# A change to a kernel

A Trainium2 kernel in raw Bass. Each change is traced through the code before it is run; then its result is given, and at the end why.

## The inputs

From the reference program:

~~~python
kernel_name = 'mk_sandwich_d1_jaxref_r8_51b853'
_drawn_inputs = setup_inputs
def setup_inputs(seed: int=0):
    np.random.seed(seed)
    _w = jnp.asarray
    def _L0_attn_setup():
        import jax, jax.numpy as jnp
        import numpy as np
        import math
        D_MODEL = 128
        NUM_HEADS = 16
        D_HEAD = D_MODEL // NUM_HEADS
        BATCH = 4
        SEQ = 256
        def _trunc_normal(key, shape, sd):
            return sd * jax.random.truncated_normal(key, -3.0, 3.0, shape, dtype=jnp.float32)
        key = jax.random.key(seed)
        kx, kq, kk, kv, ko = jax.random.split(key, 5)
        sd = (2.0 / (NUM_HEADS * D_HEAD + D_MODEL)) ** 0.5
        x = jax.random.normal(kx, (BATCH, SEQ, D_MODEL), dtype=jnp.float32)
        WQ = _trunc_normal(kq, (NUM_HEADS, D_HEAD, D_MODEL), sd)
        WK = _trunc_normal(kk, (NUM_HEADS, D_HEAD, D_MODEL), sd)
        WV = _trunc_normal(kv, (NUM_HEADS, D_HEAD, D_MODEL), sd)
        WO = _trunc_normal(ko, (NUM_HEADS, D_MODEL, D_HEAD), sd)
        return {'x': x, 'WQ': WQ, 'WK': WK, 'WV': WV, 'WO': WO}
    _L0_attn_in = _L0_attn_setup()
    def _L0_ffn_setup():
        import jax, jax.numpy as jnp
        import numpy as np
        E, D, F = (8, 128, 512)
        B, S = (4, 256)
        def _layernorm(x, g, b, eps=1e-05):
            mu = jnp.mean(x, axis=-1, keepdims=True)
            var = jnp.var(x, axis=-1, keepdims=True)
            return (x - mu) * jax.lax.rsqrt(var + eps) * g + b
        key = jax.random.key(seed)
        ks = jax.random.split(key, 5)
        return {'input_features': jax.random.normal(ks[0], (B, S, D), jnp.float32), 'centroids': jax.random.normal(ks[1], (E, D), jnp.float32) * 0.1, 'ln_g': jnp.ones((E, D), jnp.float32), 'ln_b': jnp.zeros((E, D), jnp.float32), 'w1': jax.random.normal(ks[2], (E, F, D), jnp.float32) * (1.0 / np.sqrt(D).astype(np.float32)), 'b1': jnp.zeros((E, F), jnp.float32), 'w2': jax.random.normal(ks[3], (E, D, F), jnp.float32) * (1.0 / np.sqrt(F).astype(np.float32)), 'b2': jnp.zeros((E, D), jnp.float32)}
    _L0_ffn_in = _L0_ffn_setup()
    _d = {'L0_attn_x': _L0_attn_in['x'], 'L0_attn_WQ': _L0_attn_in['WQ'], 'L0_attn_WK': _L0_attn_in['WK'], 'L0_attn_WV': _L0_attn_in['WV'], 'L0_attn_WO': _L0_attn_in['WO'], 'L0_ffn_centroids': _L0_ffn_in['centroids'], 'L0_ffn_ln_g': _L0_ffn_in['ln_g'], 'L0_ffn_ln_b': _L0_ffn_in['ln_b'], 'L0_ffn_w1': _L0_ffn_in['w1'], 'L0_ffn_b1': _L0_ffn_in['b1'], 'L0_ffn_w2': _L0_ffn_in['w2'], 'L0_ffn_b2': _L0_ffn_in['b2']}
    _x0 = _d['L0_attn_x']
    _d['L0_attn_x'] = jax.random.normal(jax.random.fold_in(jax.random.key(seed), 1), (16, 256, 128), dtype=_x0.dtype)
    del _x0
    return _d
def setup_inputs(seed=0):
    import zlib
    import numpy as np
    out = dict(_drawn_inputs(seed))
    spreads = {'L0_ffn_ln_g': (1.0, 0.2),
     'L0_ffn_ln_b': (0.0, 0.368),
     'L0_ffn_b1': (0.0, 0.375),
     'L0_ffn_b2': (0.0, 0.271)}
    factors = {}
    for name, (base, spread) in spreads.items():
        noise = np.random.default_rng([zlib.crc32(name.encode()), seed]).standard_normal(out[name].shape)
        drawn = base * np.exp(spread * noise) if base else spread * noise
        out[name] = jnp.asarray(drawn.astype(out[name].dtype))
    for name, factor in factors.items():
        out[name] = (out[name] * factor).astype(out[name].dtype)
    return out
~~~

## The kernel

This version passes the check below. Parts that the changes do not touch are left out, as marked.

~~~python
from contextlib import ExitStack
import numpy as np
import concourse.bass as bass
from concourse import mybir
ALU = mybir.AluOpType
ACT = mybir.ActivationFunctionType
AX_X = mybir.AxisListType.X
F32 = mybir.dt.float32
BF16 = mybir.dt.bfloat16
I32 = mybir.dt.int32
U32 = mybir.dt.uint32
P = 128
EPS = 1e-5
NEG = -1e30
class Nth:
    def __init__(self, k):
        self.k = k
    def plus(self, n):
        return Nth(self.k + n)
    def times(self, a, b=0):
        return a * self.k + b
    def turns(self, ring, a, b=0):
        return a * (self.k // ring) + b
    def slot(self, ring):
        return self.k % ring
    def follows(self, n):
        return self.k >= n
    def pick(self, table, width=1, step=1, b=0):
        at = self.times(step, b)
        return table[:, at:at + width]
def sandwich_kernel(nc, x, attn_w, w1x, w2t, b2, cent_t, out):
    B, SEQ, D = x.shape
    NH = 16
    DH = D // NH
    E = w1x.shape[0]
    F = w2t.shape[1] // E
    NT = B * SEQ // P
    FC = F // P
    FX = F + 2 + FC
    assert w1x.shape[2] == FX
    NG = NH // 4
    SCALE = float(DH) ** -0.5
    ST = NT + E - 1
    TOK, GATE, EPSV, BIAS, RSTD, GAIN = range(D, D + 6)
    ROW = D + 6
    CAP = (NT + 1) * P
    BASE = P * P
    assert (E - 1) * (NT + 1) + NT - P <= 2 * P
    assert D == P and SEQ == 2 * P and B % 2 == 0
    RING = 3
    UB, XR, OR, WR, ZR = 3, 14, 4, 4, 4
    LEAD = 4
    LOADS = 4
    NPAIR = 6
    SHIFT = P - 2
    xs_dram = nc.dram_tensor("xs_rows", (E * CAP + P, ROW), F32, kind="Internal").ap()
    qk_dram = nc.dram_tensor("qk_parts", (RING, 2, 3, DH, NH, SEQ), BF16, kind="Internal").ap()
    with ExitStack() as ctx:
        def sb(name, shape, dt=F32):
            return ctx.enter_context(nc.sbuf_tensor(name, shape, dt))
        def ps(name, shape, dt=F32):
            return ctx.enter_context(nc.psum_tensor(name, shape, dt))
        def sem(name):
            return ctx.enter_context(nc.semaphore(name))
# ... lines 65 to 70 left out
        identb = sb("identb", [P, P], BF16)
        causal = sb("causal", [P, 4, P], BF16)
        before = sb("before", [P, P])
# ... lines 74 to 86 left out
        xnT = sb("xnT", [P, RING, SEQ])
        qkp = sb("qkp", [P, RING, 6, SEQ], BF16)
        res1 = sb("res1", [P, 2, SEQ])
        aug = sb("aug", [P, 2 * RING * NH * SEQ], BF16)
        augv = aug[:, :].rearrange("p (s r h t) -> p s r h t", s=2, r=RING, h=NH)
        qaug, kaug = augv[:, 0], augv[:, 1]
        nmf = sb("nmf", [P, RING, NH, 2])
        nmp = sb("nmp", [P, RING, 2, 2, 16], BF16)
        nmT = sb("nmT", [32, RING, 2, P], BF16)
        vaug = sb("vaug", [P, RING, 2, NH, 32])
        p0 = sb("p0", [P, 2, 4, SEQ])
# ... lines 98 to 100 left out
        on = sb("on", [P, 2, NH, DH])
# ... lines 102 to 156 left out
        nh, nT, hs, zb, zf, zn, zo = carve(vaug, (2, D), (2, P), (2, FC, P), (2, D), (ZR, D), (2, D), (OR, D))
# ... lines 158 to 162 left out
        S = ps("S", [P, 2, 512])
        ST0 = ps("ST0", [P, 4, SEQ])
        ST1 = ps("ST1", [P, 4, P])
        O = ps("O", [P, 2, SEQ])
        MA = ps("MA", [P, 512])
        MB = ps("MB", [P, 512])
        names = ("w_attn w_cent w_ffn x_in x_next x_rest qzero kone ids_r consts pmem vmem vones "
                 "st_x agg_x ve_x rs_x nb_x xn_r xnT_r xnT_d qk_r hi_d r1_d mid_d parts_d "
                 "v_r v_d s_r red nm_hi nm_d shT_r sh_d st0_r st1_r exp0 exp1 sel0 sel1 pv o_ev "
                 "otr_r rden_d on_d onT_r onT_d y_r y_d "
                 "ln_st ln_ag ln_ve ln_rs x2_d fT_r wo_st wo_ag wo_d cm_r cm_d am_d fT_d ar_r ar_d blank "
                 "ln_sh chosen ex_d al_p al_d run_d pw_d pf_d pos_d total_r tl ends_d rt pads "
# ... lines 175 to 177 left out
        aug_in = [sem(f"aug_in{p}") for p in range(RING)]
        sh_in = [sem(f"sh_in{h}") for h in (0, 1)]
# ... lines 180 to 183 left out
        STATS = [(0, 2), (2, 2 * RING), (2 * RING, 4 * RING), (4 * RING, NT // 2 + 2 * RING), (NT // 2 + 2 * RING, NT)]
        block = ctx.enter_context(nc.Block())
        LAST = B - 1
        def x_row(b, t):
            return x_all[:, b.times(2, t), 0:D]
        def x_field(b, n, width=1):
            field = x_all[:, b.times(2):b.times(2) + 2, n:n + width]
            return field if width > 1 else field.rearrange("p t o -> p (t o)")
        def part(p, c):
            return qkp[:, p, c:6 - c:5 - 2 * c, :]
        def vgroups(p):
            return vaug[:, p].rearrange("p t (a o j) n -> p (t a) o j n", o=2, j=4)
        NA = FC // 2
        def hidden(p, c):
            if c < NA:
                return S[:, p, c * P:(c + 1) * P]
            return ST0[:, 2 * p:2 * p + 2].rearrange("p a n -> p (a n)")[:, (c - NA) * P:(c - NA + 1) * P]
        def iterations(eng, step):
            for i in range(B + 4):
                step(Nth(i))
        def tiles(eng, step):
            for k in range(-3, ST + 5):
                step(Nth(k))
        def tile(t, stage):
            n = t.plus(stage)
            return n if 0 <= n.k < ST else None
        def column(t, n):
            return w1s[:, t.slot(WR), F + n:F + n + 1]
        def load(engine, table, lo, hi, top):
            _, values = nc.values_load_multi_w_load_instructions(
                table[0:1, lo:hi], engines=[engine], min_val=0, max_val=top,
                skip_runtime_bounds_check_because="whole numbers of at least 0, clamped from above where they are made")
            return dict(zip(range(lo, hi), values))
        def experts(engine, lo):
            return load(engine, eidx, lo, min(lo + LOADS, ST), E - 1)
        def at(i, stage):
            b = i.plus(stage)
            return b if 0 <= b.k <= LAST else None
        def pad(eng, engine, lo, hi):
            for e, end in load(engine, ends, lo, hi, E * CAP - P).items():
                eng.dma_start(xs_dram[bass.ds(end, P), :], fill[:, :]).then_inc(s["pads"], 16)
        @block.sync
        def _(sp):
            xv = x.rearrange("b (t p) d -> p (b t) d", p=P)
            sp.dma_start(x_all[:, 0:2, 0:D], xv[:, 0:2, :]).then_inc(s["x_in"], 16)
            sp.dma_start(wat[:, :, :], attn_w.rearrange("k p n -> p k n")).then_inc(s["w_attn"], 16)
            sp.dma_start(x_all[:, 2:2 * RING, 0:D], xv[:, 2:2 * RING, :]).then_inc(s["x_next"], 16)
            sp.dma_start(x_all[:, 2 * RING:NT, 0:D], xv[:, 2 * RING:NT, :]).then_inc(s["x_rest"], 16)
            def parts_out(b):
                p = b.slot(RING)
                sp.wait_ge(s["parts_d"], b.times(1, 1))
                if b.follows(RING):
                    sp.wait_ge(aug_in[p], b.turns(RING, 96))
                sp.dma_start(qk_dram[p].rearrange("s c d h t -> (d h) (s c) t"), qkp[:, p]).then_inc(qk_w[p], 16)
            def parts_in(b):
                p = b.slot(RING)
                sp.wait_ge(qk_w[p], b.turns(RING, 16, 16))
                if b.follows(RING):
                    sp.wait_ge(s["st1_r"], b.times(NG, -NG * (RING - 1)))
                row = 0
                for n in (3, 2, 1):
                    rows = n * DH
                    sp.dma_start(qaug[row:row + rows, p], qk_dram[p, 0, 0:n].rearrange("c d h t -> (c d) h t"))\
                        .then_inc(aug_in[p], 16)
                    sp.dma_start(kaug[row:row + rows, p], qk_dram[p, 1, 3 - n:3].rearrange("c d h t -> (c d) h t"))\
                        .then_inc(aug_in[p], 16)
                    row += rows
            def shift(b, half):
                p = b.slot(RING)
                sp.wait_ge(s["sh_d"], b.times(2, half + 1))
                if b.follows(RING):
                    sp.wait_ge(s["st1_r"], b.times(NG, -NG * (RING - 1)))
                sp.dma_start(qaug[SHIFT:P, p, 8 * half:8 * half + 8].rearrange("c h (q t) -> c (h q) t", t=P),
                             nmT[:, p, half]).then_inc(sh_in[half], 16)
            parts_out(Nth(0))
            sp.wait_ge(s["qzero"], 1)
            sp.wait_ge(s["kone"], 1)
            parts_in(Nth(0))
            parts_out(Nth(1))
            sp.wait_ge(s["qzero"], 3)
            sp.wait_ge(s["kone"], 3)
            parts_in(Nth(1))
            shift(Nth(0), 0)
# ... lines 267 to 334 left out
            def power_x(n):
                lo, hi = STATS[n]
                pool.wait_ge(s["ve_x"], n + 1)
                g.tensor_tensor(rsx[:, lo:hi], vex[:, lo:hi], mhalf[:, lo:hi], op=ALU.pow).then_inc(s["rs_x"], 1)
# ... lines 339 to 377 left out
            g.tensor_copy(identb[:, :], ident[:, :]).then_inc(s["consts"], 1)
# ... lines 379 to 395 left out
                g.tensor_copy(table[:, :], by[:, :]).then_inc(s["consts"], 1)
# ... lines 397 to 440 left out
            def tile_step(t):
                if n := tile(t, -2):
                    power_z(n)
                if n := tile(t, -5):
                    leave(n)
            tiles(pool, tile_step)
        @block.scalar
        def _(act):
# ... lines 449 to 455 left out
            def high(b):
                p = b.slot(RING)
                act.wait_ge(s["qk_r"], b.times(1, 1))
                if b.follows(RING):
                    act.wait_ge(qk_w[p], b.turns(RING, 16))
                a.activation(part(p, 0), MB[:, :].rearrange("p (s t) -> p s t", s=2), ACT.Copy).then_inc(s["hi_d"], 1)
            def middle(b):
                p = b.slot(RING)
                act.wait_ge(s["r1_d"], b.times(1, 1))
                a.activation(part(p, 1), res1[:, :, :], ACT.Copy).then_inc(s["mid_d"], 1)
            def shift_out(b, half):
                act.wait_ge(s["shT_r"], b.times(2, half + 1))
                if b.follows(RING):
                    act.wait_ge(sh_in[half], b.times(16, 16 * (1 - RING)))
                p = b.slot(RING)
                a.activation(nmT[:, p, half], (MA, MB)[half][:, 0:P // 2].bitcast(BF16)[0:32, 0:P], ACT.Copy).then_inc(s["sh_d"], 1)
            def v_out(b):
                p = b.slot(RING)
                act.wait_ge(s["v_r"], b.times(1, 1))
                if b.follows(RING):
                    act.wait_ge(s["pv"], b.times(NG, NG * (1 - RING)))
                else:
                    act.wait_ge(s["vones"], p + 1)
                src = MB[:, 0:SEQ].rearrange("p (g o j d) -> p g o j d", o=2, j=4, d=DH)
                for odd in (0, 1):
                    last = a.activation(vgroups(p)[:, :, odd, :, 16 * odd:16 * odd + DH], src[:, :, odd], ACT.Copy)
                last.then_inc(s["v_d"], 1)
            def exp_near(i, gr):
                act.wait_ge(s["st0_r"], i.times(NG, gr + 1))
                if i.k > 0 or gr >= 2:
                    act.wait_ge(s["pv"], i.times(NG, gr - 1))
                a.activation(p0[:, gr % 2], ST0[:, :, :], ACT.Exp, scale=SCALE).then_inc(s["exp0"], 1)
            def exp_far(i, gr):
                act.wait_ge(s["st1_r"], i.times(NG, gr + 1))
                a.activation(p1[:, gr % 2], ST1[:, :, :], ACT.Exp, scale=SCALE).then_inc(s["exp1"], 1)
            def o_out(i):
                act.wait_ge(s["pv"], i.times(NG, NG))
                if i.follows(1):
                    act.wait_ge(s["otr_r"], i.times(1))
                a.activation(oT[:, :, :], O[:, :, :], ACT.Copy).then_inc(s["o_ev"], 1)
            def onT_out(i):
                act.wait_ge(s["onT_r"], i.times(1, 1))
                if i.follows(1):
                    act.wait_ge(s["y_r"], i.times(1))
                a.activation(onT[:, :], MA[:, 0:SEQ], ACT.Copy).then_inc(s["onT_d"], 1)
            def y_out(i):
                act.wait_ge(s["y_r"], i.times(1, 1))
                if i.follows(RING):
                    act.wait_ge(s["x2_d"], i.times(1, 1 - RING))
                a.activation(yb[:, i.slot(RING)], MA[:, 0:SEQ].rearrange("p (t d) -> p t d", t=2), ACT.Copy).then_inc(s["y_d"], 1)
            def fT_out(i):
                act.wait_ge(s["fT_r"], i.times(1, 1))
                if i.follows(1):
                    act.wait_ge(s["ar_r"], i.times(1))
                a.activation(fT[:, :, :], MA[:, 0:SEQ].rearrange("p (t n) -> p t n", t=2), ACT.Copy).then_inc(s["fT_d"], 1)
# ... lines 511 to 517 left out
            def exp_negative(i):
                act.wait_ge(s["am_d"], i.times(1, 1))
                a.activation(i.pick(eneg, 2, 2), i.pick(amaxr, 2, 2), ACT.Exp, scale=-1.0).then_inc(s["ex_d"], 1)
            def normalise_x(b):
                n = next(n for n, (lo, hi) in enumerate(STATS) if lo <= 2 * b.k < hi)
                act.wait_ge(s["nb_x"], n - 1)
                act.wait_ge(s["xnT_r"], b.times(1, 1 - RING))
                for t in (0, 1):
                    src = x_row(b, t)
                    last = a.activation(xn[:, b.slot(RING), t], src, ACT.Identity, scale=b.pick(rsx, 1, 2, t),
                                        bias=b.pick(nbx, 1, 2, t))
                last.then_inc(s["xn_r"], 1)
# ... lines 530 to 627 left out
        def _(pe):
            mm = nc.tensor.matmul
            m_free = [[], []]
            def take_m(k):
                for name, value in m_free[k]:
                    pe.wait_ge(s[name], value)
            def transpose_x(b):
                take_m(0)
                pe.wait_ge(s["xn_r"], b.times(1, 1))
                for t in (0, 1):
                    last = nc.tensor.transpose(MA[:, t * P:(t + 1) * P], xn[:, b.slot(RING), t], ident[:, :])
                last.then_inc(s["xnT_r"], 1)
                m_free[0] = [("xnT_d", b.times(1, 1))]
            def project_qk(b):
                take_m(1)
                pe.wait_ge(s["xnT_d"], b.times(1, 1))
                for w in (0, 1):
                    last = mm(MB[:, w * SEQ:(w + 1) * SEQ], wat[:, w], xnT[:, b.slot(RING)], start=True, stop=True)
                last.then_inc(s["qk_r"], 1)
                m_free[1] = [("hi_d", b.times(1, 1)), ("r1_d", b.times(1, 1))]
            def project_v(b):
                take_m(1)
                for t in (0, 1):
                    last = mm(MB[:, t * P:(t + 1) * P], xnT[:, b.slot(RING), t * P:(t + 1) * P], wat[:, 2],
                              start=True, stop=True)
                last.then_inc(s["v_r"], 1)
                m_free[1] = [("v_d", b.times(1, 1))]
            def transpose_shift(b, half):
                take_m(half)
                pe.wait_ge(s["nm_d"], b.times(2, half + 1))
                nc.tensor.transpose((MA, MB)[half][:, 0:P // 2].bitcast(BF16)[0:32, 0:P],
                                    nmp[:, b.slot(RING), half].rearrange("p c r -> p (c r)"), identb[:, :]).then_inc(s["shT_r"], 1)
                m_free[half] = [("sh_d", b.times(2, half + 1))]
            def scores_by_query(b, gr, u):
                p = b.slot(RING)
                n = 3 * gr + u
                if n == 0:
                    pe.wait_ge(aug_in[p], b.turns(RING, 96, 96))
                if b.k > 0 or n >= 2:
                    pe.wait_ge(s["red"], b.times(12, n - 1))
                bank = S[:, n % 2]
                q, k = qaug[0:SHIFT, p], kaug[0:SHIFT, p]
                if u == 0:
                    mm(bank, identb[:, :], causal[:, :, :], start=True, stop=False)
                    for j in range(4):
                        h = 4 * gr + j
                        last = mm(bank[:, j * P:(j + 1) * P], q[:, h, 0:P], k[:, h, 0:P], start=False, stop=(j == 3))
                else:
                    mm(bank.rearrange("p (j c n) -> p j c n", j=2, c=2)[:, :, 1], identb[:, :], causal[:, 0:2],
                       start=True, stop=False)
                    for j in range(2):
                        h = 4 * gr + 2 * (u - 1) + j
                        for kb in (0, 1):
                            last = mm(bank[:, j * SEQ + kb * P:j * SEQ + (kb + 1) * P], q[:, h, P:SEQ],
                                      k[:, h, kb * P:(kb + 1) * P], start=False, stop=(j == 1 and kb == 1))
                last.then_inc(s["s_r"], 1)
            def scores_near(i, gr):
                p = i.slot(RING)
                if gr % 2 == 0:
                    pe.wait_ge(sh_in[gr // 2], i.times(16, 16))
                if i.k > 0 or gr > 0:
                    pe.wait_ge(s["exp0"], i.times(NG, gr))
                for j in range(4):
                    h = 4 * gr + j
                    last = mm(ST0[:, j], kaug[:, p, h, 0:P], qaug[:, p, h], start=True, stop=True)
                last.then_inc(s["st0_r"], 1)
            def scores_far(i, gr):
                p = i.slot(RING)
                if i.k > 0 or gr > 0:
                    pe.wait_ge(s["exp1"], i.times(NG, gr))
                for j in range(4):
                    h = 4 * gr + j
                    last = mm(ST1[:, j], kaug[:, p, h, P:SEQ], qaug[:, p, h, P:SEQ], start=True, stop=True)
                last.then_inc(s["st1_r"], 1)
            def weigh_values(i, gr):
                p, odd = i.slot(RING), gr % 2
                if gr == 0:
                    pe.wait_ge(s["v_d"], i.times(1, 1))
                if i.k > 0 and gr == 0:
                    pe.wait_ge(s["o_ev"], i.times(1))
                pe.wait_ge(s["sel0"], i.times(NG, gr + 1))
                for j in range(4):
                    mm(O[32 * j:32 * j + 32, gr // 2, :], vaug[:, p, 0, 4 * gr + j], p0[:, odd, j],
                       start=not odd, stop=False)
                pe.wait_ge(s["sel1"], i.times(NG, gr + 1))
                for j in range(4):
                    last = mm(O[32 * j:32 * j + 32, gr // 2, P:SEQ], vaug[:, p, 1, 4 * gr + j], p1[:, odd, j],
                              start=False, stop=bool(odd))
                last.then_inc(s["pv"], 1)
            def transpose_o(i):
                take_m(1)
                pe.wait_ge(s["o_ev"], i.times(1, 1))
                for qb in (0, 1):
                    for half in (0, 1):
                        at = 2 * qb + half
                        last = nc.tensor.transpose(MB[:, at * P:(at + 1) * P], oT[:, half, qb * P:(qb + 1) * P], ident[:, :])
                last.then_inc(s["otr_r"], 1)
                m_free[1] = [("on_d", i.times(1, 1))]
            def transpose_on(i):
                take_m(0)
                pe.wait_ge(s["on_d"], i.times(1, 1))
                for qb in (0, 1):
                    last = nc.tensor.transpose(MA[:, qb * P:(qb + 1) * P], on[:, qb].rearrange("p h v -> p (h v)"), ident[:, :])
                last.then_inc(s["onT_r"], 1)
                m_free[0] = [("onT_d", i.times(1, 1))]
            def project_o(i):
                take_m(0)
                if i.k == 0:
                    pe.wait_ge(s["wo_d"], 1)
                for qb in (0, 1):
                    last = mm(MA[:, qb * P:(qb + 1) * P], onT[:, qb * P:(qb + 1) * P], wo[:, :], start=True, stop=True)
                last.then_inc(s["y_r"], 1)
                m_free[0] = [("y_d", i.times(1, 1))]
            def transpose_f(i):
                take_m(0)
                pe.wait_ge(s["x2_d"], i.times(1, 1))
                for t in (0, 1):
                    last = nc.tensor.transpose(MA[:, t * P:(t + 1) * P], x_row(i, t), ident[:, :])
                last.then_inc(s["fT_r"], 1)
                m_free[0] = [("fT_d", i.times(1, 1))]
            def centroid_sums():
                take_m(1)
                pe.wait_ge(s["w_cent"], 16)
                mm(MB[:, 0:E], ones[:, :], cent[:, :], start=True, stop=True).then_inc(s["cm_r"], 1)
                m_free[1] = [("cm_d", 1)]
            def affinities_and_ranks(n, ln, last):
                take_m(1)
                if ln:
                    pe.wait_ge(s["fT_d"], ln.times(1, 1))
                    for t in (0, 1):
                        ins = mm(MB[:, t * E:(t + 1) * E], fT[:, t], centc[:, :], start=True, stop=True)
                if last:
                    pe.wait_ge(s["run_d"], last.times(2, 2))
                    rank_m = MB[:, 2 * E:4 * E].rearrange("p (t e) -> p t e", e=E)
                    mm(rank_m, beforeb[:, :], last.pick(hot, 2, 2), start=True, stop=False)
                    ins = mm(rank_m, onesb[:, :], last.pick(run, 2, 2), start=False, stop=True)
                ins.then_inc(s["ar_r"], 1)
                m_free[1] = [("ar_d", n.times(1, 1))]
            pe.wait_ge(s["consts"], 2)
            pe.wait_ge(s["w_attn"], 16)
            for n in (0, 1):
                transpose_x(Nth(n))
# ... lines 770 to 772 left out
            transpose_x(Nth(2))
            pe.wait_ge(s["consts"], 6)
            for gr in range(NG):
                for u in range(3):
                    scores_by_query(Nth(0), gr, u)
                if gr == 1:
                    transpose_shift(Nth(0), 0)
                if gr == 2:
                    project_qk(Nth(2))
            def step(i):
                t, new, nxt, old, l2, ln, last = (at(i, n) for n in (0, 3, 1, -1, -2, -3, -4))
                for gr in range(NG):
                    if t:
                        scores_near(t, gr)
                    if nxt:
                        scores_by_query(nxt, gr, 0)
                    if gr == 0 and l2:
                        project_o(l2)
                    if gr == 1 and i.k == 1:
                        centroid_sums()
                    if gr == 1 and (ln or last):
                        affinities_and_ranks(i.plus(-3), ln, last)
                    if gr == 2 and nxt:
                        transpose_shift(nxt, 0)
                    if gr == 2 and new:
                        project_qk(new)
                    if gr == 3 and old:
                        transpose_on(old)
                    if t:
                        scores_far(t, gr)
                    if gr == 1 and new:
                        transpose_x(new)
                    if nxt:
                        scores_by_query(nxt, gr, 1)
                    if gr == 0 and t:
                        transpose_shift(t, 1)
                    if gr == 0 and old:
                        weigh_values(old, 3)
                    if gr == 0 and ln:
                        transpose_f(ln)
                    if gr > 0 and t:
                        weigh_values(t, gr - 1)
                    if gr == 1 and old:
                        transpose_o(old)
                    if nxt:
                        scores_by_query(nxt, gr, 2)
                    if gr == 3 and nxt:
                        project_v(nxt)
            iterations(pe, step)
            take_m(0)
            mm(MA[:, 0:E], onesb[:, :], run[:, NT], start=True, stop=True).then_inc(s["total_r"], 1)
            pe.wait_ge(s["rt"], 1)
            pe.wait_ge(s["w_ffn"], 16 * (E + 1))
            kept = {}
            def enter(t):
# ... lines 828 to 865 left out
        def _(dve):
            v = nc.vector
            def ones_of_values(p):
                v.memset(vgroups(p)[:, :, 0, :, DH:DH + 1], 1.0)
                v.memset(vgroups(p)[:, :, 1, :, 16 + DH:17 + DH], 1.0).then_inc(s["vones"], 1)
            def x_stats(n, k=None):
                lo, hi = STATS[n]
                if k is not None:
                    lo, hi = lo + k, min(lo + k + 1, hi)
                for t in range(lo, hi):
                    ins = v.bn_stats(stx[:, t], x_all[:, t, 0:D])
                    if t == STATS[n][1] - 1:
                        ins.then_inc(s["st_x"], 1)
            def x_variance(n):
                lo, hi = STATS[n]
                dve.wait_ge(s["st_x"], n + 1)
                for t in range(lo, hi):
                    last = v.bn_aggr(mvx[:, t], stx[:, t])
                last.then_inc(s["agg_x"], 1)
                dve.wait_ge(s["agg_x"], n + 1)
                v.tensor_scalar_add(vex[:, lo:hi], mvx[:, lo:hi, 1], EPS).then_inc(s["ve_x"], 1)
            v.memset(qaug[:, 0].bitcast(F32), 0.0).then_inc(s["qzero"], 1)
            dve.wait_ge(s["x_in"], 16)
            x_stats(0)
            x_variance(0)
            def x_bias(n):
                lo, hi = STATS[n]
                dve.wait_ge(s["rs_x"], n + 1)
                v.scalar_tensor_tensor(out=nbx[:, lo:hi], in0=mvx[:, lo:hi, 0], scalar=-1.0, in1=rsx[:, lo:hi],
                                       op0=ALU.mult, op1=ALU.mult).then_inc(s["nb_x"], 1)
            def normalise_x(b):
                p = b.slot(RING)
                for t in (0, 1):
                    src = x_row(b, t)
                    last = v.tensor_scalar(xn[:, p, t], src, b.pick(mvx, 1, 2, t)[:, :, 0], b.pick(rsx, 1, 2, t),
                                           ALU.subtract, ALU.mult)
                last.then_inc(s["xn_r"], 1)
            def residue(b):
                dve.wait_ge(s["hi_d"], b.times(1, 1))
                if b.follows(1):
                    dve.wait_ge(s["parts_d"], b.times(1))
                v.tensor_tensor(res1[:, :, :], MB[:, :].rearrange("p (s t) -> p s t", s=2), part(b.slot(RING), 0),
                                ALU.subtract).then_inc(s["r1_d"], 1)
            def maxima(b, gr, u):
                p = b.slot(RING)
                n = 3 * gr + u
                dve.wait_ge(s["s_r"], b.times(12, n + 1))
                if u == 0:
                    dst, k = nmf[:, p, 4 * gr:4 * gr + 4, 0], 4
                else:
                    dst, k = nmf[:, p, 4 * gr + 2 * (u - 1):4 * gr + 2 * u, 1], 2
                v.tensor_reduce(dst, S[:, n % 2].rearrange("p (j n) -> p j n", j=k), op=ALU.max, axis=AX_X,
                                negate=True).then_inc(s["red"], 1)
            def maxima_and_stats(i, b, gr, u):
                maxima(b, gr, u)
                if i.k < 2:
                    x_stats(i.k + 3, 3 * gr + u)
            def shift_parts(b, half):
                p = b.slot(RING)
                src = nmf[:, p, 8 * half:8 * half + 8].rearrange("p h q -> p (h q)")
                dve.wait_ge(s["red"], b.times(12, 6 * half + 6))
                if b.follows(RING):
                    dve.wait_ge(s["shT_r"], b.times(2, half + 1 - 2 * RING))
                v.tensor_copy(nmp[:, p, half, 0], src).then_inc(s["nm_hi"], 1)
                dve.wait_ge(s["nm_hi"], b.times(2, half + 1))
                v.tensor_tensor(nmp[:, p, half, 1], src, nmp[:, p, half, 0], ALU.subtract).then_inc(s["nm_d"], 1)
            def divide(i):
                mo = MB[:, :].rearrange("p (h n) -> p h n", n=16)
                dve.wait_ge(s["otr_r"], i.times(1, 1))
                v.reciprocal(rden[:, :], mo[:, :, DH]).then_inc(s["rden_d"], 1)
                dve.wait_ge(s["rden_d"], i.times(1, 1))
                if i.follows(1):
                    dve.wait_ge(s["onT_r"], i.times(1))
                v.tensor_tensor(on[:, :, :, :].rearrange("p b h d -> p (b h) d"), mo[:, :, 0:DH],
                                rden[:, :].unsqueeze(2).to_broadcast([P, 2 * NH, DH]), ALU.mult).then_inc(s["on_d"], 1)
            def centre_wo(n):
                if n == 0:
# ... lines 943 to 949 left out
            def centre_centroids():
                dve.wait_ge(s["cm_r"], 1)
                v.scalar_tensor_tensor(out=centc[:, :], in0=MB[:, 0:E], scalar=-1.0 / D, in1=cent[:, :],
                                       op0=ALU.mult, op1=ALU.add).then_inc(s["cm_d"], 1)
            def ln_src(b, n):
                if n == 0:
                    return lambda t: yb[:, b.slot(RING), t]
                return lambda t: x_row(b, t)
            def moments(b, n):
                return mv_x2[:, b.slot(2)] if n else mv_y[:, :]
            def ln_stats(b, n):
                dve.wait_ge(s[("y_d", "x2_d")[n]], b.times(1, 1))
                for t in (0, 1):
                    last = v.bn_stats(st_ln[:, n, t], ln_src(b, n)(t))
                last.then_inc(s["ln_st"], 1)
# ... lines 965 to 1013 left out
            def scale_max(b):
                dve.wait_ge(s["chosen"], b.times(4, 1))
                dve.wait_ge(s["ln_rs"], b.times(2, 2))
                v.tensor_tensor(b.pick(amaxr, 2, 2), b.pick(amax, 2, 2), x_field(b, RSTD),
                                ALU.mult).then_inc(s["am_d"], 1)
# ... lines 1019 to 1027 left out
            def ln_shift(b):
                dve.wait_ge(s["ln_rs"], b.times(2, 2))
                v.scalar_tensor_tensor(out=x_field(b, BIAS), in0=moments(b, 1)[:, :, 0], scalar=-1.0, in1=x_field(b, GAIN),
                                       op0=ALU.mult, op1=ALU.mult).then_inc(s["ln_sh"], 1)
            def place(b, n):
# ... lines 1033 to 1039 left out
                if n == 2:
                    dve.wait_ge(s["pf_d"], b.times(1, 1))
                    v.tensor_scalar(b.pick(pos, 2, 2), b.pick(posf, 2, 2), float(BASE), None, ALU.add).then_inc(s["pos_d"], 1)
            dve.wait_ge(s["rs_x"], 1)
            normalise_x(Nth(0))
            dve.wait_ge(s["x_next"], 16)
            x_stats(1)
            x_variance(1)
            v.memset(vaug[:, 0], 0.0).then_inc(s["vmem"], 1)
            dve.wait_ge(s["vmem"], 1)
            ones_of_values(0)
            dve.wait_ge(s["rs_x"], 2)
            normalise_x(Nth(1))
            residue(Nth(0))
            v.memset(qaug[:, 1].bitcast(F32), 0.0).then_inc(s["qzero"], 1)
            v.memset(qaug[:, 2].bitcast(F32), 0.0).then_inc(s["qzero"], 1)
            residue(Nth(1))
            normalise_x(Nth(2))
            dve.wait_ge(s["x_rest"], 16)
            x_stats(2)
            x_variance(2)
            v.memset(vaug[:, 1], 0.0)
            v.memset(vaug[:, 2], 0.0).then_inc(s["vmem"], 1)
            dve.wait_ge(s["vmem"], 2)
            ones_of_values(1)
            ones_of_values(2)
# ... lines 1066 to 1157 left out
            def link(ins):
                chain[0] += 1
                ins.then_inc(s["tl"], 1)
                dve.wait_ge(s["tl"], chain[0])
# ... lines 1162 to 1206 left out
            def statistics(t):
                dve.wait_ge(s["zf_d"], t.times(1, 1))
                v.bn_stats(stz[:, t.slot(2)], zf[:, t.slot(ZR)]).then_inc(s["st_z"], 1)
            def aggregate(t):
                dve.wait_ge(s["st_z"], t.times(1, 1))
                v.bn_aggr(mvz[:, t.slot(ZR)], stz[:, t.slot(2)]).then_inc(s["agg_z"], 1)
# ... lines 1213 to 1247 left out
def kernel(L0_attn_x, L0_attn_WQ, L0_attn_WK, L0_attn_WV, L0_attn_WO, L0_ffn_centroids, L0_ffn_ln_g, L0_ffn_ln_b,
           L0_ffn_w1, L0_ffn_b1, L0_ffn_w2, L0_ffn_b2):
    import concourse.bacc as bacc
    from concourse.bass_utils import run_bass_kernel_spmd
    nh, dh, d = L0_attn_WQ.shape
    e, f, _ = L0_ffn_w1.shape
    attn_w = np.stack([np.asarray(w).transpose(2, 1, 0).reshape(d, nh * dh) for w in (L0_attn_WQ, L0_attn_WK)]
                      + [np.asarray(L0_attn_WV).reshape(nh * dh, d).T]
                      + [np.asarray(L0_attn_WO).transpose(0, 2, 1).reshape(2, 2, 4, dh, d).transpose(0, 2, 1, 3, 4)
                         .reshape(nh * dh, d)])
# ... lines 1258 to 1264 left out
    ins, args = {}, {}
    for name, value in arrays.items():
        value = np.ascontiguousarray(value)
        ins[f"in_{name}"] = value
        args[name] = nc.dram_tensor(f"in_{name}", value.shape, mybir.dt.from_np(value.dtype), kind="ExternalInput").ap()
    out = nc.dram_tensor("out_x", tuple(L0_attn_x.shape), F32, kind="ExternalOutput").ap()
# ... lines 1271 to 1273 left out
~~~

## The check

Each version is built for the chip and then run in the instruction-level simulator with its race detector on. The run must end, and the outputs must be finite and agree with the reference within bounds. A version can fail by a data race, a semaphore race, a deadlock, NaN or inf, wrong values, a read of memory that it has not written, or a refusal by the build. The simulator fills memory that was never written with NaN and refuses most reads of bytes that still belong to an earlier tile.

## Change 1, to the kernel above

~~~diff
--- before.py
+++ after.py
@@ -52,7 +52,8 @@
     LEAD = 4
     LOADS = 4
     NPAIR = 6
-    SHIFT = P - 2
+    HALF = P // 2
+    SHIFT = 6 * DH
     xs_dram = nc.dram_tensor("xs_rows", (E * CAP + P, ROW), F32, kind="Internal").ap()
     qk_dram = nc.dram_tensor("qk_parts", (RING, 2, 3, DH, NH, SEQ), BF16, kind="Internal").ap()
     with ExitStack() as ctx:
@@ -87,11 +88,11 @@
         xnT = sb("xnT", [P, RING, SEQ])
         qkp = sb("qkp", [P, RING, 6, SEQ], BF16)
         res1 = sb("res1", [P, 2, SEQ])
-        aug = sb("aug", [P, 2 * RING * NH * SEQ], BF16)
-        augv = aug[:, :].rearrange("p (s r h t) -> p s r h t", s=2, r=RING, h=NH)
+        aug = sb("aug", [P, RING * NH * SEQ], BF16)
+        augv = aug[:, :].rearrange("p (s r j t) -> p s r j t", s=2, r=RING, t=SEQ)
         qaug, kaug = augv[:, 0], augv[:, 1]
-        nmf = sb("nmf", [P, RING, NH, 2])
-        nmp = sb("nmp", [P, RING, 2, 2, 16], BF16)
+        nmf = sb("nmf", [P, RING, 2, 2, 8])
+        nmp = sb("nmp", [P, RING, 2, 2, 2, 8], BF16)
         nmT = sb("nmT", [32, RING, 2, P], BF16)
         vaug = sb("vaug", [P, RING, 2, NH, 32])
         p0 = sb("p0", [P, 2, 4, SEQ])
@@ -166,7 +167,7 @@
         O = ps("O", [P, 2, SEQ])
         MA = ps("MA", [P, 512])
         MB = ps("MB", [P, 512])
-        names = ("w_attn w_cent w_ffn x_in x_next x_rest qzero kone ids_r consts pmem vmem vones "
+        names = ("w_attn w_cent w_ffn x_in x_next x_rest kone ids_r consts pmem vmem vones "
                  "st_x agg_x ve_x rs_x nb_x xn_r xnT_r xnT_d qk_r hi_d r1_d mid_d parts_d "
                  "v_r v_d s_r red nm_hi nm_d shT_r sh_d st0_r st1_r exp0 exp1 sel0 sel1 pv o_ev "
                  "otr_r rden_d on_d onT_r onT_d y_r y_d "
@@ -233,34 +234,35 @@
                 p = b.slot(RING)
                 sp.wait_ge(s["parts_d"], b.times(1, 1))
                 if b.follows(RING):
-                    sp.wait_ge(aug_in[p], b.turns(RING, 96))
+                    sp.wait_ge(aug_in[p], b.turns(RING, 192))
                 sp.dma_start(qk_dram[p].rearrange("s c d h t -> (d h) (s c) t"), qkp[:, p]).then_inc(qk_w[p], 16)
             def parts_in(b):
                 p = b.slot(RING)
                 sp.wait_ge(qk_w[p], b.turns(RING, 16, 16))
                 if b.follows(RING):
                     sp.wait_ge(s["st1_r"], b.times(NG, -NG * (RING - 1)))
-                row = 0
-                for n in (3, 2, 1):
-                    rows = n * DH
-                    sp.dma_start(qaug[row:row + rows, p], qk_dram[p, 0, 0:n].rearrange("c d h t -> (c d) h t"))\
-                        .then_inc(aug_in[p], 16)
-                    sp.dma_start(kaug[row:row + rows, p], qk_dram[p, 1, 3 - n:3].rearrange("c d h t -> (c d) h t"))\
-                        .then_inc(aug_in[p], 16)
-                    row += rows
+                for g in (0, 1):
+                    row, heads = HALF * g, slice(NH // 2 * g, NH // 2 * (g + 1))
+                    for n in (3, 2, 1):
+                        rows = n * DH
+                        sp.dma_start(qaug[row:row + rows, p], qk_dram[p, 0, 0:n, :, heads].rearrange("c d h t -> (c d) h t"))\
+                            .then_inc(aug_in[p], 16)
+                        sp.dma_start(kaug[row:row + rows, p], qk_dram[p, 1, 3 - n:3, :, heads].rearrange("c d h t -> (c d) h t"))\
+                            .then_inc(aug_in[p], 16)
+                        row += rows
             def shift(b, half):
                 p = b.slot(RING)
                 sp.wait_ge(s["sh_d"], b.times(2, half + 1))
                 if b.follows(RING):
                     sp.wait_ge(s["st1_r"], b.times(NG, -NG * (RING - 1)))
-                sp.dma_start(qaug[SHIFT:P, p, 8 * half:8 * half + 8].rearrange("c h (q t) -> c (h q) t", t=P),
-                             nmT[:, p, half]).then_inc(sh_in[half], 16)
+                for g in (0, 1):
+                    row = HALF * g + SHIFT
+                    sp.dma_start(qaug[row:row + 2, p, 4 * half:4 * half + 4].rearrange("c j (q t) -> c (j q) t", t=P),
+                                 nmT[16 * g:16 * g + 16, p, half]).then_inc(sh_in[half], 16)
             parts_out(Nth(0))
-            sp.wait_ge(s["qzero"], 1)
             sp.wait_ge(s["kone"], 1)
             parts_in(Nth(0))
             parts_out(Nth(1))
-            sp.wait_ge(s["qzero"], 3)
             sp.wait_ge(s["kone"], 3)
             parts_in(Nth(1))
             shift(Nth(0), 0)
@@ -466,7 +468,7 @@
             def shift_out(b, half):
                 act.wait_ge(s["shT_r"], b.times(2, half + 1))
                 if b.follows(RING):
-                    act.wait_ge(sh_in[half], b.times(16, 16 * (1 - RING)))
+                    act.wait_ge(sh_in[half], b.times(32, 32 * (1 - RING)))
                 p = b.slot(RING)
                 a.activation(nmT[:, p, half], (MA, MB)[half][:, 0:P // 2].bitcast(BF16)[0:32, 0:P], ACT.Copy).then_inc(s["sh_d"], 1)
             def v_out(b):
@@ -656,49 +658,54 @@
                 take_m(half)
                 pe.wait_ge(s["nm_d"], b.times(2, half + 1))
                 nc.tensor.transpose((MA, MB)[half][:, 0:P // 2].bitcast(BF16)[0:32, 0:P],
-                                    nmp[:, b.slot(RING), half].rearrange("p c r -> p (c r)"), identb[:, :]).then_inc(s["shT_r"], 1)
+                                    nmp[:, b.slot(RING), half].rearrange("p g c r -> p (g c r)"), identb[:, :]).then_inc(s["shT_r"], 1)
                 m_free[half] = [("sh_d", b.times(2, half + 1))]
-            def scores_by_query(b, gr, u):
-                p = b.slot(RING)
-                n = 3 * gr + u
-                if n == 0:
-                    pe.wait_ge(aug_in[p], b.turns(RING, 96, 96))
-                if b.k > 0 or n >= 2:
-                    pe.wait_ge(s["red"], b.times(12, n - 1))
-                bank = S[:, n % 2]
-                q, k = qaug[0:SHIFT, p], kaug[0:SHIFT, p]
-                if u == 0:
-                    mm(bank, identb[:, :], causal[:, :, :], start=True, stop=False)
-                    for j in range(4):
-                        h = 4 * gr + j
-                        last = mm(bank[:, j * P:(j + 1) * P], q[:, h, 0:P], k[:, h, 0:P], start=False, stop=(j == 3))
-                else:
-                    mm(bank.rearrange("p (j c n) -> p j c n", j=2, c=2)[:, :, 1], identb[:, :], causal[:, 0:2],
-                       start=True, stop=False)
-                    for j in range(2):
-                        h = 4 * gr + 2 * (u - 1) + j
-                        for kb in (0, 1):
-                            last = mm(bank[:, j * SEQ + kb * P:j * SEQ + (kb + 1) * P], q[:, h, P:SEQ],
-                                      k[:, h, kb * P:(kb + 1) * P], start=False, stop=(j == 1 and kb == 1))
-                last.then_inc(s["s_r"], 1)
+            def tile_rows(table, p, g, rows):
+                return table[HALF * g:HALF * g + rows, p]
+            def scores_by_query(b, m):
+                p, half = b.slot(RING), m // 3
+                if m == 0:
+                    pe.wait_ge(aug_in[p], b.turns(RING, 192, 192))
+                for g in (0, 1):
+                    if b.k > 0 or m > 0:
+                        pe.wait_ge(s["red"], b.times(12, 2 * m + g - 1))
+                    if m % 3 == 0:
+                        mm(S[:, g], identb[:, :], causal[:, :, :], start=True, stop=False)
+                    else:
+                        mm(S[:, g].rearrange("p (j c n) -> p j c n", j=2, c=2)[:, :, 1], identb[:, :], causal[:, 0:2],
+                           start=True, stop=False)
+                for n in range(4):
+                    for g in (0, 1):
+                        q, k = tile_rows(qaug, p, g, SHIFT), tile_rows(kaug, p, g, SHIFT)
+                        if m % 3 == 0:
+                            j = 4 * half + n
+                            ins = mm(S[:, g, n * P:(n + 1) * P], q[:, j, 0:P], k[:, j, 0:P], start=False, stop=(n == 3))
+                        else:
+                            j, kb = 4 * half + 2 * (m % 3 - 1) + n // 2, n % 2
+                            ins = mm(S[:, g, n * P:(n + 1) * P], q[:, j, P:SEQ], k[:, j, kb * P:(kb + 1) * P],
+                                     start=False, stop=(n == 3))
+                        if n == 3:
+                            ins.then_inc(s["s_r"], 1)
             def scores_near(i, gr):
                 p = i.slot(RING)
                 if gr % 2 == 0:
-                    pe.wait_ge(sh_in[gr // 2], i.times(16, 16))
+                    pe.wait_ge(sh_in[gr // 2], i.times(32, 32))
                 if i.k > 0 or gr > 0:
                     pe.wait_ge(s["exp0"], i.times(NG, gr))
-                for j in range(4):
-                    h = 4 * gr + j
-                    last = mm(ST0[:, j], kaug[:, p, h, 0:P], qaug[:, p, h], start=True, stop=True)
+                for jj in (0, 1):
+                    for g in (0, 1):
+                        q, k = tile_rows(qaug, p, g, SHIFT + 2), tile_rows(kaug, p, g, SHIFT + 2)
+                        last = mm(ST0[:, 2 * g + jj], k[:, 2 * gr + jj, 0:P], q[:, 2 * gr + jj], start=True, stop=True)
                 last.then_inc(s["st0_r"], 1)
-            def scores_far(i, gr):
+            def scores_far(i, gr, g):
                 p = i.slot(RING)
-                if i.k > 0 or gr > 0:
+                if g == 0 and (i.k > 0 or gr > 0):
                     pe.wait_ge(s["exp1"], i.times(NG, gr))
-                for j in range(4):
-                    h = 4 * gr + j
-                    last = mm(ST1[:, j], kaug[:, p, h, P:SEQ], qaug[:, p, h, P:SEQ], start=True, stop=True)
-                last.then_inc(s["st1_r"], 1)
+                for jj in (0, 1):
+                    q, k = tile_rows(qaug, p, g, SHIFT + 2), tile_rows(kaug, p, g, SHIFT + 2)
+                    last = mm(ST1[:, 2 * g + jj], k[:, 2 * gr + jj, P:SEQ], q[:, 2 * gr + jj, P:SEQ], start=True, stop=True)
+                if g:
+                    last.then_inc(s["st1_r"], 1)
             def weigh_values(i, gr):
                 p, odd = i.slot(RING), gr % 2
                 if gr == 0:
@@ -773,8 +780,8 @@
             transpose_x(Nth(2))
             pe.wait_ge(s["consts"], 6)
             for gr in range(NG):
-                for u in range(3):
-                    scores_by_query(Nth(0), gr, u)
+                for m in ((0, 1), (2,), (3, 4), (5,))[gr]:
+                    scores_by_query(Nth(0), m)
                 if gr == 1:
                     transpose_shift(Nth(0), 0)
                 if gr == 2:
@@ -784,38 +791,45 @@
                 for gr in range(NG):
                     if t:
                         scores_near(t, gr)
+                        scores_far(t, gr, 0)
                     if nxt:
-                        scores_by_query(nxt, gr, 0)
-                    if gr == 0 and l2:
+                        scores_by_query(nxt, (0, 2, 3, 5)[gr])
+                    if gr == 0 and l2 and not nxt:
+                        project_o(l2)
+                    if gr == 1 and not nxt:
+                        affinities_and_ranks(i.plus(-3), ln, last)
+                    if gr == 2 and t and not nxt:
+                        weigh_values(t, 1)
+                    if gr == 3 and old and not nxt:
+                        transpose_on(old)
+                    if t:
+                        scores_far(t, gr, 1)
+                    if gr == 0 and t:
+                        transpose_shift(t, 1)
+                    if gr == 0 and l2 and nxt:
                         project_o(l2)
                     if gr == 1 and i.k == 1:
                         centroid_sums()
-                    if gr == 1 and (ln or last):
+                    if gr == 1 and (ln or last) and nxt:
                         affinities_and_ranks(i.plus(-3), ln, last)
+                    if gr == 3 and old and nxt:
+                        transpose_on(old)
+                    if gr == 0 and old:
+                        weigh_values(old, 3)
+                    if gr in (1, 3) and t or gr == 2 and t and nxt:
+                        weigh_values(t, gr - 1)
+                    if gr == 0 and ln:
+                        transpose_f(ln)
+                    if gr == 1 and new:
+                        transpose_x(new)
+                    if gr == 1 and old:
+                        transpose_o(old)
                     if gr == 2 and nxt:
                         transpose_shift(nxt, 0)
                     if gr == 2 and new:
                         project_qk(new)
-                    if gr == 3 and old:
-                        transpose_on(old)
-                    if t:
-                        scores_far(t, gr)
-                    if gr == 1 and new:
-                        transpose_x(new)
-                    if nxt:
-                        scores_by_query(nxt, gr, 1)
-                    if gr == 0 and t:
-                        transpose_shift(t, 1)
-                    if gr == 0 and old:
-                        weigh_values(old, 3)
-                    if gr == 0 and ln:
-                        transpose_f(ln)
-                    if gr > 0 and t:
-                        weigh_values(t, gr - 1)
-                    if gr == 1 and old:
-                        transpose_o(old)
-                    if nxt:
-                        scores_by_query(nxt, gr, 2)
+                    if gr in (0, 2) and nxt:
+                        scores_by_query(nxt, (1, None, 4)[gr])
                     if gr == 3 and nxt:
                         project_v(nxt)
             iterations(pe, step)
@@ -884,7 +898,6 @@
                 last.then_inc(s["agg_x"], 1)
                 dve.wait_ge(s["agg_x"], n + 1)
                 v.tensor_scalar_add(vex[:, lo:hi], mvx[:, lo:hi, 1], EPS).then_inc(s["ve_x"], 1)
-            v.memset(qaug[:, 0].bitcast(F32), 0.0).then_inc(s["qzero"], 1)
             dve.wait_ge(s["x_in"], 16)
             x_stats(0)
             x_variance(0)
@@ -910,11 +923,13 @@
                 p = b.slot(RING)
                 n = 3 * gr + u
                 dve.wait_ge(s["s_r"], b.times(12, n + 1))
-                if u == 0:
-                    dst, k = nmf[:, p, 4 * gr:4 * gr + 4, 0], 4
+                m, g = n // 2, n % 2
+                if m % 3 == 0:
+                    dst, k = nmf[:, p, m // 3, g, 0:8:2], 4
                 else:
-                    dst, k = nmf[:, p, 4 * gr + 2 * (u - 1):4 * gr + 2 * u, 1], 2
-                v.tensor_reduce(dst, S[:, n % 2].rearrange("p (j n) -> p j n", j=k), op=ALU.max, axis=AX_X,
+                    at = 4 * (m % 3 - 1) + 1
+                    dst, k = nmf[:, p, m // 3, g, at:at + 3:2], 2
+                v.tensor_reduce(dst, S[:, g].rearrange("p (j n) -> p j n", j=k), op=ALU.max, axis=AX_X,
                                 negate=True).then_inc(s["red"], 1)
             def maxima_and_stats(i, b, gr, u):
                 maxima(b, gr, u)
@@ -922,13 +937,13 @@
                     x_stats(i.k + 3, 3 * gr + u)
             def shift_parts(b, half):
                 p = b.slot(RING)
-                src = nmf[:, p, 8 * half:8 * half + 8].rearrange("p h q -> p (h q)")
+                src = nmf[:, p, half]
                 dve.wait_ge(s["red"], b.times(12, 6 * half + 6))
                 if b.follows(RING):
                     dve.wait_ge(s["shT_r"], b.times(2, half + 1 - 2 * RING))
-                v.tensor_copy(nmp[:, p, half, 0], src).then_inc(s["nm_hi"], 1)
+                v.tensor_copy(nmp[:, p, half, :, 0], src).then_inc(s["nm_hi"], 1)
                 dve.wait_ge(s["nm_hi"], b.times(2, half + 1))
-                v.tensor_tensor(nmp[:, p, half, 1], src, nmp[:, p, half, 0], ALU.subtract).then_inc(s["nm_d"], 1)
+                v.tensor_tensor(nmp[:, p, half, :, 1], src, nmp[:, p, half, :, 0], ALU.subtract).then_inc(s["nm_d"], 1)
             def divide(i):
                 mo = MB[:, :].rearrange("p (h n) -> p h n", n=16)
                 dve.wait_ge(s["otr_r"], i.times(1, 1))
@@ -1051,8 +1066,6 @@
             dve.wait_ge(s["rs_x"], 2)
             normalise_x(Nth(1))
             residue(Nth(0))
-            v.memset(qaug[:, 1].bitcast(F32), 0.0).then_inc(s["qzero"], 1)
-            v.memset(qaug[:, 2].bitcast(F32), 0.0).then_inc(s["qzero"], 1)
             residue(Nth(1))
             normalise_x(Nth(2))
             dve.wait_ge(s["x_rest"], 16)
@@ -1251,7 +1264,8 @@
     from concourse.bass_utils import run_bass_kernel_spmd
     nh, dh, d = L0_attn_WQ.shape
     e, f, _ = L0_ffn_w1.shape
-    attn_w = np.stack([np.asarray(w).transpose(2, 1, 0).reshape(d, nh * dh) for w in (L0_attn_WQ, L0_attn_WK)]
+    attn_w = np.stack([np.asarray(w).reshape(4, 2, 2, dh, d).transpose(4, 3, 1, 0, 2).reshape(d, nh * dh)
+                       for w in (L0_attn_WQ, L0_attn_WK)]
                       + [np.asarray(L0_attn_WV).reshape(nh * dh, d).T]
                       + [np.asarray(L0_attn_WO).transpose(0, 2, 1).reshape(2, 2, 4, dh, d).transpose(0, 2, 1, 3, 4)
                          .reshape(nh * dh, d)])
~~~

### Trace

1. Hunks in order.
- `SHIFT` goes from 126 to `6 * DH` = 48; `HALF` = 64 is new.
- `aug` halves; `qaug` and `kaug` become [128, 3, 8, 256]; `nmf` is [P,3,2,2,8], `nmp` is [P,3,2,2,2,8].
- Semaphore `qzero` is removed, with its three memsets and two waits.
- `parts_out`, `parts_in`: twelve DMAs a batch, rows from `HALF * g`; `aug_in` counts 192.
- `shift`: two DMAs into rows 48:50 and 112:114; `sh_in` counts 32; `shift_out` follows.
- `transpose_shift`: new rearrange of `nmp`.
- `scores_by_query(b, m)`: both banks of `S`, two row tiles; `red`, `s_r`.
- `scores_near`, `scores_far(i, gr, g)`: 50-row operands; `ST0`, `ST1`; `st1_r` only at g = 1.
- The PE prologue and `step` are reordered.
- `maxima`, `shift_parts`: new indices.
- Host permutation of WQ and WK.

2. DMA counts. `parts_in` issues 2·3·2 = 12 DMAs, 192 a batch. `b.turns(RING, 192, 192)` gives 192 at b = 0, 384 at b = 3, 1152 at b = 15. `parts_out` at b = 3 waits for 192, the whole of batch 0's reads. `shift` adds 32 a batch and half. `scores_near` waits for 32(i+1); `shift_out` at b = 3 waits for 96 − 64 = 32, batch 0. Can DMAs of the next batch fill these counts early? `sh_in[0]` for batch i+1 needs `transpose_shift(nxt, 0)` at gr 2, behind the PE wait at gr 0. `sh_in[1]` for i+1 is transposed in step i+1. Each count is the full total.

3. Are unwritten rows read now that the zeroing is gone? `scores_by_query` reads rows 0:48 and 64:112, filled by `parts_in` (24+16+8 = 48). `scores_near` reads `qaug` rows 48:50 and 112:114 at j = 2·gr + jj; `shift(b, half)` writes j = 4·half to 4·half+3, and gr // 2 = half. All of `qaug` that is read has a writer. `kaug` rows 48:50 and 112:114 must hold ones. They come from the producer of `kone`, which is left out and which the diff does not touch. In the passing code rows 48:126 of `kaug` met zeros in `qaug` and had to be finite, and rows 126:128 were ones. The kept wait `sp.wait_ge(s["kone"], 1)` before `parts_in` fits a fill that covers rows 0:48 as well. The printed lines show no fault here and do not prove the value.

4. Head order. `reshape(4, 2, 2, dh, d)` gives h = 4a + 2b + c; the transposed column order is (d, b, a, c), so stored head h' = 8b + 2a + c. Then g = b and j = 2a + c. In `scores_near`, j = 2·gr + jj gives head 4·gr + 2g + jj, written to `ST0[:, 2 * g + jj]`. `weigh_values` pairs slot j with `vaug[..., 4 * gr + j]`. Heads match.

5. Maxima layout. For m % 3 = 0, `0:8:2` holds index 2·jl for query block 0. For m % 3 = 1, `1:4:2` holds indices 1 and 3 (jl = 0, 1); for 2, indices 5 and 7. So r = (jl, q). After the transpose `nmT` partition = 16g + 8c + r, and the destination `c (j q) t` walks c, jl, q in the same order. The shifts land on the right head and query.

6. `red` and `s_r`. Twelve increments a batch, in order n = 2m + g. The wait 12b + 2m + g − 1 is the reduce of n − 2, the previous user of bank g: m = 1, g = 0 waits for 1; b = 1, m = 0, g = 1 waits for 12. `shift_parts` half 0 needs `red` 6, m = 0 to 2. In the prologue m = 2 comes at gr 1, ahead of `transpose_shift(Nth(0), 0)`.

7. Row tiles and PSUM banks. The Trainium skill, "PSUM — Partial Sum Buffer", states that matmuls from different row tiles may not write one bank at the same time, that software must synchronise them, and that the chip raises a collision or gives wrong sums otherwise. `S[:, g]` gives each tile its own bank. `ST0` is 4 KiB; slots 0, 1 (g = 0) and 2, 3 (g = 1) fall in different banks. `ST1` is [P, 4, P] fp32, 2048 bytes, one bank. `scores_far(t, gr, 0)` writes it from rows 0:50, `scores_far(t, gr, 1)` from rows 64:114.

8. What orders those two writes? The g = 0 matmuls carry no increment (`if g:`). The g = 1 call has no wait (`if g == 0 and ...`). The change relies on what stands between. With `nxt`, `scores_by_query` lies between: full-array `identb` matmuls and waits on `red`. At i = 15, `nxt` is absent, and `project_o`, `affinities_and_ranks`, `weigh_values(t, 1)` or `transpose_on` lies between, each a 128-row matmul. Does a semaphore chain cover the g = 0 writes? At gr 0, m = 0 waits for `red` 12·nxt, from matmuls of the previous step, issued before `scores_far(t, 0, 0)`. That is no chain. The Trainium skill, "TensorE: Matmul & The Clock Gate", states that matmuls start and end in program order and that those on different row groups run concurrently. A 128-row matmul in between uses the row groups of both tiles, so the two ST1 writes cannot stream together. The separation holds at all four gr, with and without `nxt`; it rests on the array, not on a semaphore.

9. The same question for `S[:, 1]`: the full-array mask matmul is followed by the tile at row 64. They share row groups and are of different tiling modes; g = 0's matmul into `S[:, 0]` lies between. Only the first matmul in each bank has `start=True`; unmasked columns have clear bits and are overwritten. In `ST1` each `start=True` clears bits, not data, and nothing accumulates.

10. Readers of `ST1`. `exp_far` waits for `st1_r`, raised on the last g = 1 matmul, which ends after the g = 0 ones. The `exp1` wait 4i + gr at g = 0 covers both later writes.

11. Does the new order deadlock? The `step` bodies of ACT and DVE are left out and unchanged. PE now demands `red` earlier: m = 2 at gr 1 needs `red` 4, one reduce beyond DVE's first three, and m = 5 at gr 3 needs 10. A cycle arises if DVE blocks between those reduces on PE work now placed later. `divide(old)` needs `transpose_o` at gr 1, which follows m = 2 (`red` 4) and precedes m = 3 (`red` 6). `shift_parts` half 0 follows `red` 6, with s_r 6 given at gr 1. `transpose_shift(nxt, 0)` and `project_qk` now follow m = 3 (`red` 6) and precede m = 4; `residue` waits on them, and m = 4 needs `red` 8, whose `s_r` 8 is already given. The relative order of MA users (shift 0, `transpose_on`, `project_o`, `transpose_f`, `transpose_x`) and MB users is kept. `exp1` is now needed right after `scores_near`; `exp_far(gr−1)` needs only `st1_r` from the previous group. No cycle appears in the printed lines.

12. Unguarded call: `if gr == 1 and not nxt: affinities_and_ranks`. At i = 15 to 18 `ln` exists (12 to 15); at i = 19 `last` = 15. `ins` is always bound. `weigh_values(t, 1)` is issued once either way.

13. Weighing. No fault is certain on the printed lines. The riskiest new access is the pair of row-tile writes into the single bank `ST1`, closed by the full-array matmuls between them, such as `mm(S[:, g], identb[:, :], causal...)`; a bank conflict there ranks first among possible failures, a deadlock with the unseen ACT and DVE order second, the unseen `kaug` fill third. The forecast is a pass, with moderate confidence.

Verdict before the run: it passes the check (chance of passing: 60 in 100).

### Result

The version failed with a data race.

~~~text
PsumBankConflict: PSUM bank conflict (core 0): PE WRITE(ST1) and the earlier PE WRITE(ST1) both use PSUM bank 4, partitions 0-31, and nothing orders them: the earlier instruction is PE instruction #81 and engine PE is only synchronized with PE instructions through #75. PSUM collision: two Tensor Engine matmuls from different row tiles (stationary operands at SBUF partitions 0 and 64, tiling mode 64x128) write the same PSUM bank quadrant (partitions 0-127 and 0-127) without ordering. The PE array runs different row tiles of one tiling mode concurrently; on trn2 this is NRT error 1004 (PSUM_COLLISION) at 4 or more fp32 columns per matmul and silently wrong sums at 1-2 columns.
Prior Instruction I-3616 :  PE Matmult out=[dt.float32@ST1_set+128:[[512, 128], [1, 128]]] in=[dt.bfloat16@aug_set+384:[[12288, 50], [1, 128]], dt.bfloat16@aug_set+6528:[[12288, 50], [1, 128]]] start_tensor_calc=True stop_tensor_calc=True tile_size=(64, 128) tile_position=(0, 0) 
Current Instruction I-3630 :  PE Matmult out=[dt.float32@ST1_set+256:[[512, 128], [1, 128]]] in=[dt.bfloat16@aug_set+786560:[[12288, 50], [1, 128]], dt.bfloat16@aug_set+792704:[[12288, 50], [1, 128]]] start_tensor_calc=True stop_tensor_calc=True tile_size=(64, 128) tile_position=(64, 0) 
~~~

## Trying a fix

The message pairs two ST1 writes. The prior one, offset 128, is slot 1 from row tile (0, 0): `scores_far(t, gr, 0)` at jj = 1. The current one, offset 256, is slot 2 from tile (64, 0): g = 1 at jj = 0. Both fall in bank 4. The earlier is PE #81, while PE is synchronized only through #75. The change split heads over two row tiles, left g = 0 without an increment (`if g:`) and g = 1 without a wait. Step 8 saw both gaps but let the full-array matmuls between count as order; their `red` waits cover older matmuls. A repair that keeps both row tiles writing this one bank must make PE wait for completion of the g = 0 pair. All eight PSUM banks are taken, so ST1 cannot be split. `S` and `ST0` keep one row tile per bank, and `exp1` orders the next group's g = 0.

~~~diff
--- before.py
+++ after.py
@@ -168,5 +168,5 @@
         MA = ps("MA", [P, 512])
         MB = ps("MB", [P, 512])
-        names = ("w_attn w_cent w_ffn x_in x_next x_rest kone ids_r consts pmem vmem vones "
+        names = ("w_attn w_cent w_ffn x_in x_next x_rest st1_h kone ids_r consts pmem vmem vones "
                  "st_x agg_x ve_x rs_x nb_x xn_r xnT_r xnT_d qk_r hi_d r1_d mid_d parts_d "
                  "v_r v_d s_r red nm_hi nm_d shT_r sh_d st0_r st1_r exp0 exp1 sel0 sel1 pv o_ev "
@@ -700,4 +700,6 @@
             def scores_far(i, gr, g):
                 p = i.slot(RING)
+                if g:
+                    pe.wait_ge(s["st1_h"], i.times(NG, gr + 1))
                 if g == 0 and (i.k > 0 or gr > 0):
                     pe.wait_ge(s["exp1"], i.times(NG, gr))
@@ -705,6 +707,5 @@
                     q, k = tile_rows(qaug, p, g, SHIFT + 2), tile_rows(kaug, p, g, SHIFT + 2)
                     last = mm(ST1[:, 2 * g + jj], k[:, 2 * gr + jj, P:SEQ], q[:, 2 * gr + jj, P:SEQ], start=True, stop=True)
-                if g:
-                    last.then_inc(s["st1_r"], 1)
+                last.then_inc(s["st1_r" if g else "st1_h"], 1)
             def weigh_values(i, gr):
                 p, odd = i.slot(RING), gr % 2
~~~

The g = 0 call raises `st1_h` on its last matmul, once per group, so the total after group gr of batch i is 4i + gr + 1, which the g = 1 call awaits. The increment precedes its wait in PE order, so no deadlock is added. The semaphore takes the place freed by `qzero`. What remains is what the first stop may have hidden: the left-out ACT and DVE order, and the values of the `kaug` ones rows. Chance of passing: 82 in 100.

The patched version passed the check.

The pass confirms that the wait on `st1_h` orders the two tiles' writes to `ST1`; the patched version was not run on a chip. It cures the fault and keeps both row tiles. It gives up only the chance for the g = 1 pair to start before the g = 0 pair ends. "`S` and `ST0` keep one row tile per bank" is too broad: each bank of `S` also takes full-array mask matmuls.

## Why change 1 failed

The rule is in the message and in the Trainium skill, "PSUM — Partial Sum Buffer": two row tiles of one tiling mode may not write one bank quadrant at the same time, and software must synchronise them. An overlap raises error 1004, or gives silently wrong sums when the matmuls are 1 or 2 columns wide. Before the change `ST1` was written with 128-row operands, so a single row tile filled the bank and queue order was enough.

The trace in hindsight. Step 7 found the shared bank and cited the rule that software must synchronise row tiles. Step 8 then saw both gaps and called the `red` waits "no chain". It closed the suspicion anyway: "A 128-row matmul in between uses the row groups of both tiles, so the two ST1 writes cannot stream together", adding that this "rests on the array, not on a semaphore". That inference was assumed, and it is not an order that the check accepts. No run here shows whether the array alone would keep the two writes apart on a chip. Together with the shared bank of step 7 and the "no chain" of step 8, the printed `if g:` and `if g == 0 and (...)` were enough to forecast the conflict. Step 13 ranked this conflict first among possible failures, yet repeated the closure and forecast a pass.

Step 11 feared a deadlock and found none, and the patched version ran to its end. The numbers of steps 2, 4 and 6 hold when recounted. The fill of `kaug` that steps 3 and 13 left open caused no failure in that run.

To carry over. When a change splits matmuls into row tiles, compute the bank of each output. Where two row tiles of one tiling mode write one bank quadrant, look between the two writes for an explicit PE drain, or for a PE wait that can be met only after the first tile's matmul has completed. The wait may count that matmul's own increment, as `st1_h` does, or reach it through another engine, as `exp1` does for the next group. The check does not accept other matmuls issued between them in place of that wait or drain.
